# A change to a kernel

A Trainium2 kernel in raw Bass. Each change is traced through the code before it is run; then its result is given, and at the end why.

## The inputs

From the reference program:

~~~python
kernel_name = 'mk_gnn_ffn_d2_gnn_r8_2d706c'
~~~

The reference program's inputs, by name, type and shape:

~~~text
x: float32 [1536, 512]
src: int32 [49152]
dst: int32 [49152]
L0_gnn_img_feats: float32 [64, 36, 1024]
L0_gnn_Wf: float32 [512, 256]
L0_gnn_bf: float32 [256]
L0_gnn_Wi: float32 [1024, 256]
L0_gnn_bi: float32 [256]
L0_gnn_Wa: float32 [256, 1]
L0_gnn_ba: float32 [1]
L0_gnn_Wn: float32 [512, 512]
L0_gnn_bn: float32 [512]
L0_gnn_Wim: float32 [1024, 512]
L0_gnn_bim: float32 [512]
L0_gnn_Wap: float32 [1024, 512]
L0_gnn_bap: float32 [512]
L0_ffn_router_w: float32 [512, 8]
L0_ffn_w1: float32 [8, 512, 256]
L0_ffn_b1: float32 [8, 256]
L0_ffn_w2: float32 [8, 256, 512]
L0_ffn_b2: float32 [8, 512]
L0_ffn_gamma: float32 [8, 512]
L0_ffn_beta: float32 [8, 512]
L1_gnn_w_self: float32 [512, 512]
L1_gnn_w_neigh: float32 [512, 512]
L1_gnn_bias: float32 [512]
L1_gnn_gamma: float32 [512]
L1_gnn_beta: float32 [512]
~~~

## The kernel

This version passes the check below. Parts that the changes do not touch are left out, as marked.

~~~python
from contextlib import ExitStack
import concourse.bass as bass
from concourse import mybir
ALU = mybir.AluOpType
ACT = mybir.ActivationFunctionType
F32 = mybir.dt.float32
F32R = mybir.dt.float32r
BF16 = mybir.dt.bfloat16
I32 = mybir.dt.int32
U32 = mybir.dt.uint32
U16 = mybir.dt.uint16
I16 = mybir.dt.int16
AX_X = mybir.AxisListType.X
P = 128
RSQRT_MAGIC = 1597463007.0
TOPK = 2
# ... lines 17 to 19 left out
def gnn_moe_kernel(nc, x, src, dst, img, wf, bf, wi, bi, wa, ba, wn, bn, wim, bim, wap, bap,
                   router, w1, b1, w2, b2, ffn_gamma, ffn_beta,
                   w_self, w_neigh, l1_bias, l1_gamma, l1_beta, out, xf_dram, y_dram):
    N, D = x.shape
    NB = N // P
    DC = D // P
    NJ = N // 512
    JB = 512 // P
    EC = src.shape[1]
    KI, R = img.shape[1], img.shape[2]
    PJ = wf.shape[1]
    PC = PJ // P
    NE, F = w1.shape[0], w1.shape[2]
    FC = F // P
    NCH = (N * TOPK + NE * (P - 1)) // P
    SW = 32
    LOGIT_BANKS = (0, 1, 6)
    GC = 4
    EG = EC // GC
# ... lines 39 to 44 stand in the diff
            return ctx.enter_context(nc.sbuf_tensor(name, shape, dt))
        def sem(name):
            return ctx.enter_context(nc.semaphore(name))
        ps = ctx.enter_context(nc.psum_tensor("ps", [P, 8, 512], F32))
        AX = 0
        AW = AX + NB * D
        AH = AW + NE * DC * F
        AT = AH + NB * D
        AN = AT + NB * D
# ... lines 54 to 58 left out
        rows_hi = beneath("rows_hi", AN, NB * D)[:].rearrange("p (b d) -> p b d", b=NB)
        rows_lo = [beneath(f"rows_lo{k}", a, NB * D)[:].rearrange("p (b d) -> p b d", b=NB)
                   for k, a in enumerate((AX, AW))]
        arena = sb("arena", [P, 4 * NB * D + NE * DC * F])
        def at(start, size):
            return arena[:, start:start + size]
        x_sb = at(AX, NB * D).rearrange("p (b d) -> p b d", b=NB)
        xn = at(AN, NB * D).rearrange("p (b d) -> p b d", b=NB)
        xT = at(AT, NB * D).rearrange("p (c n) -> p c n", c=DC)
        hT = at(AH, NB * D).rearrange("p (c n) -> p c n", c=DC)
        node_proj = at(AX, PC * N).rearrange("p (m n) -> p m n", m=PC)
        tanh_t = [at(AX + PC * N, PC * N).rearrange("p (m n) -> p m n", m=PC)] + [
            at(AN + k * PC * N, PC * N).rearrange("p (m n) -> p m n", m=PC) for k in range(2)]
        wi_sb = at(AH, KI * PJ).rearrange("p (k n) -> p k n", k=KI)
        wim_sb = at(AH + KI * PJ, KI * D).rearrange("p (k n) -> p k n", k=KI)
        wf_sb = at(AW, DC * PJ).rearrange("p (k n) -> p k n", k=DC)
        wn_sb = at(AW + DC * PJ, DC * D).rearrange("p (k n) -> p k n", k=DC)
        wap_sb = at(AW + DC * (PJ + D), 2 * DC * D).rearrange("p (k n) -> p k n", k=2 * DC)
        w1_sb = at(AW, NE * DC * F)
        w2_sb = at(AH, NE * FC * D)
        w2_cut = NB * D // (FC * D)
        b1_row = at(AH + NE * FC * D, NE * F)
        b2_row = at(AH + NE * FC * D + NE * F, NE * D)
        gamma_row = at(AH + NE * FC * D + NE * F + NE * D, NE * D)
        y_top = at(AT, TOPK * NB * D).rearrange("p (k b d) -> p k b d", k=TOPK, b=NB)
        ws_sb = at(AW + NB * D, DC * D).rearrange("p (k n) -> p k n", k=DC)
        wg_sb = at(AW, DC * D).rearrange("p (k n) -> p k n", k=DC)
        xn3 = at(AW, NB * D).rearrange("p (b d) -> p b d", b=NB)
        assert NB * D + DC * D <= NE * DC * F
        assert AH + NE * FC * D + NE * F + 2 * NE * D <= AN + NB * D
        counts = sb("counts", [P, NB, N], U16)
        work_r = beneath("work_r", 0, 6656)
        work = sb("work", [P, 6656])
# ... lines 92 to 102 left out
        def pair_rows(start, n):
            return at(start, n * OC // 2).bitcast(I16).rearrange("p (n c) -> p n c", c=OC)
        num_win = pair_rows(AH, WW)
        oh_win = [pair_rows(AH + (k + 1) * WW * OC // 2, WW).bitcast(BF16) for k in range(4)]
        oh_lo = [pair_rows((AW, AH - DC * PJ)[k // 2] + (k % 2) * P * OC // 2, P).bitcast(BF16) for k in range(4)]
        assert P * OC == DC * PJ and 5 * WW * OC // 2 <= NB * D and DC * (2 * PJ + 3 * D) <= NE * DC * F
        att = work[:, 0:NB * R].rearrange("p (b r) -> p b r", b=NB)
        region_col = work[:, 0:3 * R].rearrange("p (b r) -> p b r", b=3)
        logits_T = at(AN, N)
# ... lines 112 to 114 left out
        out_t = work[:, 2048:2048 + 2 * D].rearrange("p (b d) -> p b d", b=2)
        gate_T = work[:, 0:N]
        xs = work[:, 0:1024].rearrange("p (b d) -> p b d", b=2)
        xb = work[:, 1024:2048].rearrange("p (b d) -> p b d", b=2)
        xsT = work[:, 2048:3072].rearrange("p (b c n) -> p b c n", b=2, c=DC)
        hb = work[:, 3072:3072 + 2 * F].rearrange("p (b f) -> p b f", b=2)
        hbT = work[:, 3584:3584 + 2 * F].rearrange("p (b c n) -> p b c n", b=2, c=FC)
        yt = work[:, 4096:5120].rearrange("p (b d) -> p b d", b=2)
# ... lines 123 to 129 stand in the diff
        nib_pos = work[:, 3776:3776 + NB * 3].rearrange("p (b c) -> p b c", b=NB)
        mark = work[:, 3840:3840 + NB]
        is_shl = work[:, 3856:3856 + NB]
        is_shr = work[:, 3872:3872 + NB]
        not_shl = work[:, 3888:3888 + NB]
        val_f = work[:, 3904:3904 + NB]
        val_i = work[:, 3920:3920 + NB].bitcast(I32)
        sa_i = work[:, 3936:3936 + NB].bitcast(I32)
        shl_i = work[:, 3952:3952 + NB].bitcast(I32)
        shr_i = work[:, 3968:3968 + NB].bitcast(I32)
        shl_f = work[:, 3984:3984 + NB]
        shr_f = work[:, 4000:4000 + NB]
        res_i = work[:, 4016:4016 + NB].bitcast(I32)
        out_ni = work[:, 4032:4032 + 2 * NB].rearrange("p (b k) -> p b k", b=NB).bitcast(I32)
        out_nf = work[:, 4064:4064 + 2 * NB].rearrange("p (b k) -> p b k", b=NB)
        out_oh = work[:, 4096:4096 + NB * 32].rearrange("p (b k i) -> p b k i", b=NB, k=2)
        amp = work[:, 4480:4480 + NB]
# ... lines 147 to 158 left out
        iota_f = sb("iota_f", [P, P])
# ... lines 160 to 162 left out
        first_key = sb("first_key", [P, 16])
# ... lines 164 to 171 left out
        row_bias = sb("row_bias", [P, D])
        img_bias = sb("img_bias", [P, PC, R])
        img_ctx = work[:, 4608:4608 + D]
        stats = sb("stats", [P, NB, 6])
        mv = sb("mv", [P, NB, 2])
        var_e = sb("var_e", [P, NB])
        rstd = sb("rstd", [P, NB])
        nt_a = sb("nt_a", [P, NB])
        nt_b = sb("nt_b", [P, NB])
# ... lines 181 to 186 left out
        rw_sb = sb("rw_sb", [P, DC, NE])
        logits = sb("logits", [P, NB, NE])
# ... lines 189 to 193 left out
        gates = sb("gates", [P, TOPK, NB])
# ... lines 195 to 220 left out
        x_in = [sem(f"x_in{g}") for g in range(XG)]
# ... lines 222 to 225 left out
        x_again = [sem(f"x_again{g}") for g in range(XG)]
# ... lines 227 to 229 left out
        l1w_in = sem("l1w_in")
# ... lines 231 to 249 left out
        xn_ready = sem("xn_ready")
        tr_ps = sem("tr_ps")
        tr_sb = sem("tr_sb")
# ... lines 253 to 283 left out
        agg_sb = sem("agg_sb")
        out_ps = sem("out_ps")
        out_read = sem("out_read")
        router_ps = sem("router_ps")
# ... lines 288 to 310 left out
        y_out = [sem(f"y_out{i}") for i in range(2)]
        y_top_in = [sem(f"y_top_in{b}") for b in range(NB)]
        yv_ready = sem("yv_ready")
        es_ready = sem("es_ready")
        em_ready = sem("em_ready")
# ... lines 316 to 321 stand in the diff
        TR_XF = TR_ATT + NJ
        TR_GATE = TR_XF + NB
        TR_X3 = TR_GATE + NJ
        xb_dram = x.rearrange("(b p) d -> p b d", p=P)
        out_dram = out.rearrange("(b p) d -> p b d", p=P)
        block = ctx.enter_context(nc.Block())
        @block.sync
        def _(sp):
            sp.dma_start(src_i, src).then_inc(edges_in, 16)
            sp.dma_start(dst_i, dst).then_inc(edges_in, 16)
            for g in range(XG):
                sp.dma_start(x_sb[:, g * GB:(g + 1) * GB, :], xb_dram[:, g * GB:(g + 1) * GB, :]).then_inc(x_in[g], 16)
# ... lines 334 to 345 left out
            sp.dma_start(row_bias[:], bap.partition_broadcast(P)).then_inc(gnnw_in, 16)
            sp.dma_start(rw_sb[:], router.rearrange("(k p) n -> p k n", p=P)).then_inc(gnnw_in, 16)
            sp.dma_start(beta_sb[:], ffn_beta).then_inc(gnnw_in, 16)
            sp.wait_ge(agg_ps, DC * NJ)
            for g in range(XG):
                sp.dma_start(x_sb[:, g * GB:(g + 1) * GB, :], xb_dram[:, g * GB:(g + 1) * GB, :]).then_inc(
# ... lines 352 to 358 left out
            sp.wait_ge(xn_ready, 2 * NB)
            sp.dma_start(xf_dram.rearrange("(b p) d -> p b d", p=P), xn).then_inc(xf_out, 16)
            sp.wait_ge(router_ps, 1)
# ... lines 362 to 366 left out
            def store(j, b):
                sp.wait_ge(yg_ready, j + 1)
                sp.dma_start(y_dram[bass.ds(j * P, P), :], yu[:, b, :]).then_inc(y_out[b], 16)
# ... lines 370 to 374 left out
            sp.dma_start(ws_sb, w_self.rearrange("(k p) n -> p k n", p=P)).then_inc(l1w_in, 16)
            sp.dma_start(row_bias[:], l1_bias.partition_broadcast(P)).then_inc(l1w_in, 16)
            sp.wait_ge(xs_ps, NCH)
            sp.wait_ge(xb_ready, NCH)
            sp.dma_start(l1g_row, l1_gamma.partition_broadcast(P)).then_inc(l1w_in, 16)
            sp.dma_start(l1b_row, l1_beta.partition_broadcast(P)).then_inc(l1w_in, 16)
            sp.wait_ge(agg_ps, 2 * DC * NJ)
            sp.dma_start(wg_sb, w_neigh.rearrange("(k p) n -> p k n", p=P)).then_inc(wg_in, 16)
            for b in range(NB):
                sp.wait_ge(fin_ready, b + 1)
                sp.dma_start(out_dram[:, b, :], x_sb[:, b, :]).then_inc(out_done, 16)
# ... lines 386 to 389 left out
        def _(pool):
# ... lines 391 to 406 left out
            def gather(j):
# ... lines 408 to 414 left out
                pool.indirect_dma_start(out=xs[:, j % 2, :], out_offset=None, in_=xf_dram,
                                        in_offset=bass.IndirectOffsetOnAxis(tok[:, j:j + 1], 0)
                                        ).then_inc(xs_in[j % 2], 16)
            def scale(j):
                e = pool.value_load(chunk_e[0:1, j:j + 1], min_val=0, max_val=NE - 1)
                pool.wait_ge(yu_ready, j + 1)
                pool.tensor_tensor(yu[:, j % 2, :], yu[:, j % 2, :], gamma_row[:, bass.ds(e * D, D)],
                                   ALU.mult).then_inc(yg_ready, 1)
            gather(0)
            for j in range(NCH):
# ... lines 425 to 432 left out
                pool.tensor_tensor(xb[:, j % 2, :], xs[:, j % 2, :], b2_row[:, bass.ds(e * D, D)],
                                   ALU.add).then_inc(xb_ready, 1)
                if j >= 3:
                    scale(j - 3)
            for j in range(NCH - 3, NCH):
                scale(j)
            for i in range(2):
                pool.wait_ge(y_out[i], 16 * ((NCH + 1 - i) // 2))
            pool.wait_ge(yg_ready, NCH)
            for b in range(NB):
                for k in range(TOPK):
                    pool.indirect_dma_start(out=y_top[:, k, b, :], out_offset=None, in_=y_dram,
                                            in_offset=bass.IndirectOffsetOnAxis(slot_i[:, k, b:b + 1].bitcast(U32), 0)
                                            ).then_inc(y_top_in[b], 16)
            for b in range(NB):
                pool.wait_ge(hi_ready, b + 1)
# ... lines 449 to 454 stand in the diff
            pe.wait_ge(img_in, 80)
            for m in range(PC):
                for k in range(KI):
                    last = mm(ps[:, 0, m * R:(m + 1) * R], wi_sb[:, k, m * P:(m + 1) * P], img_sb[:, k, :],
                              start=(k == 0), stop=(k == KI - 1))
            last.then_inc(img_ps, 1)
            for k in range(KI):
                last = mm(ps[0:R, 1, :], img_sb[:, k, :], wim_sb[:, k, :], start=(k == 0), stop=(k == KI - 1))
            last.then_inc(img_ps, 1)
            def turn(t, pieces):
                if t >= 2:
                    pe.wait_ge(tr_sb, t - 1)
                if TR_H1 + 2 <= t < TR_ATT + 2:
                    pe.wait_ge(lo_ready, t - TR_H1 - 1)
                for to, fr in pieces:
                    last = nc.tensor.transpose(to, fr, ident[0:fr.shape[0], 0:fr.shape[0]])
                last.then_inc(tr_ps, 1)
            def turn_rows(t0, rows, ready, n0):
                for b in range(NB):
                    pe.wait_ge(ready, n0 + b + 1)
                    bank = ps[:, 6 + (t0 + b) % 2, :]
                    turn(t0 + b, [(bank[:, c * P:(c + 1) * P], rows[:, b, c * P:(c + 1) * P]) for c in range(DC)])
            pe.wait_ge(consts_ready, 9)
            turn_rows(TR_X, xn, xn_ready, 0)
            pe.wait_ge(edges_f, 1)
            pe.wait_ge(img_bias_ready, 1)
            mm(ps[:, 0, 0:EG], row0[:], dst_f[:, 0:EC:GC], start=True, stop=True).then_inc(base_ps, 1)
            pe.wait_ge(attw_in, 48)
            pe.wait_ge(tr_sb, TR_X + NB)
            for t in range(PC * NJ):
# ... lines 485 to 487 left out
                for k in range(DC):
                    last = mm(ps[:, 2 + t % 4, :], wf_sb[:, k, m * P:(m + 1) * P], xT[:, k, j * 512:(j + 1) * 512],
# ... lines 490 to 493 left out
            mm(ps[:, 1, 0:1], ones_bf[:], outside_bf[:], start=True, stop=True).then_inc(outside_ps, 1)
# ... lines 495 to 554 left out
            mm(ps[:, 1, 0:1], ones_bf[:], over_bf[:], start=True, stop=True).then_inc(over_ps, 1)
            for b in range(NB):
                pe.wait_ge(h1_sb, DC * (b // JB + 1))
                bank = ps[:, 6 + (TR_H1 + b) % 2, :]
                turn(TR_H1 + b, [(bank[:, c * P:(c + 1) * P], hT[:, c, b * P:(b + 1) * P]) for c in range(DC)])
            pe.wait_ge(att_ready, 1)
            for j in range(NJ):
                bank = ps[0:R, 6 + (TR_ATT + j) % 2, :]
# ... lines 563 to 565 left out
            def add_rest(layer, j):
                for s in range(NB):
# ... lines 568 to 571 left out
                    else:
                        pe.wait_ge(lo_ready, NB + s + 1)
                        mm(ps[:, 6 + j % 2, :], ones_r, cf_rest[:, n % 2, :], start=False, stop=False)
                    for m in range(DC):
                        for rows in (rows_hi, rows_lo[layer]):
                            last = mm(ps[:, (j * DC + m) % 6, :], rows[:, s, m * P:(m + 1) * P], cf_rest[:, n % 2, :],
                                      start=False, stop=False)
                    last.then_inc(rest_used, 1)
            def aggregate(layer):
                for j in range(NJ):
                    if layer == 1:
                        if j < 2:
                            pe.wait_ge(tr_sb, TR_X3 + NB)
                        else:
                            pe.wait_ge(deg_read, j - 1)
                    for m in range(DC):
                        t = (layer * NJ + j) * DC + m
                        if t >= 6 and (layer == 0 or j * DC + m >= 6):
                            pe.wait_ge(agg_sb, t - 5)
                    for s in range(NB):
# ... lines 592 to 598 left out
                        for m in range(DC):
                            bank = ps[:, (j * DC + m) % 6, :]
                            mm(bank, rows_hi[:, s, m * P:(m + 1) * P], cf[:, n % 3, :], start=(s == 0), stop=False)
                            last = mm(bank, rows_lo[layer][:, s, m * P:(m + 1) * P], cf[:, n % 3, :], start=False,
# ... lines 603 to 605 left out
                        if layer == 1:
                            last = mm(ps[:, 6 + j % 2, :], ones_r, cf[:, n % 3, :], start=(s == 0),
                                      stop=(s == NB - 1))
                        last.then_inc(cf_used, 1)
                    if layer == 0:
                        for m in range(DC):
                            mm(ps[:, (j * DC + m) % 6, :], img_ctx[0:R, m * P:(m + 1) * P],
# ... lines 613 to 637 stand in the diff
                   sel_bf[:, (NB - 1 - s) * NE:(2 * NB - 1 - s) * NE], start=(s == 0), stop=(s == NB - 1))
            for b in range(NB):
                last = mm(ps[:, 2, 0:NE], ones_bf[:], sel_bf[:, (NB - 1 + b) * NE:(NB + b) * NE],
                          start=(b == 0), stop=(b == NB - 1))
            last.then_inc(pos_ps, 1)
            for n in range(TOPK * NB):
                pe.wait_ge(slot_oh, n + 1)
                mm(ps[:, 3, 0:2 * SW], lo_oh[:, n % 2, :], hi_oh[:, n % 2, :],
                   start=(n == 0), stop=(n == TOPK * NB - 1)).then_inc(slot_ps, 1)
            pe.wait_ge(gatew_ready, 1)
            for j in range(NJ):
                bank = ps[0:NE, 6 + (TR_GATE + j) % 2, :]
                turn(TR_GATE + j, [(bank[:, i * P:(i + 1) * P], gate_w[:, 0, j * JB + i, :]) for i in range(JB)])
            pe.wait_ge(tr_sb, TR_GATE + NJ)
            for b in range(NB):
                if b >= 2:
                    pe.wait_ge(beta_read, b - 1)
                mm(ps[:, 4 + b % 2, :], gate_T[0:NE, b * P:(b + 1) * P], beta_sb[:], start=True,
# ... lines 656 to 669 left out
            def hidden(j, b, free):
# ... lines 671 to 674 left out
                for k in range(DC):
                    last = mm(ps[:, b, 0:F], xsT[:, b, k, :], w1_sb[:, bass.ds(e * (DC * F) + k * F, F)],
# ... lines 677 to 716 left out
            pe.wait_ge(l1w_in, 64)
            pe.wait_ge(agg_sb, 2 * DC * NJ)
            pe.wait_ge(deg_read, NJ)
            def own(b):
                if b >= 8:
                    pe.wait_ge(l1_read, b - 7)
# ... lines 723 to 727 left out
            for b in range(NB):
# ... lines 729 to 731 left out
                last.then_inc(l1_ps, 1)
# ... lines 733 to 735 left out
        def _(act):
            def evac(to, fr):
                return nc.scalar.activation(to, fr, ACT.Copy)
            def evac_turned(t0, to, rows=P):
                for b in range(NB):
                    act.wait_ge(tr_ps, t0 + b + 1)
                    evac(to(b), ps[:, 6 + (t0 + b) % 2, :].rearrange("p (c n) -> p c n", c=DC)).then_inc(tr_sb, 1)
# ... lines 743 to 781 left out
            for j in range(NJ):
                t = TR_ATT + j
                act.wait_ge(tr_ps, t + 1)
                evac(attT[0:R, j * 512:(j + 1) * 512], ps[0:R, 6 + t % 2, :]).then_inc(tr_sb, 1)
            for t in range(DC * NJ):
                j, m = t // DC, t % DC
                act.wait_ge(agg_ps, t + 1)
                nc.scalar.activation(xT[:, m, j * 512:(j + 1) * 512], ps[:, (j * DC + m) % 6, :], ACT.Identity,
                                     bias=bim_sb[:, m:m + 1]).then_inc(agg_sb, 1)
# ... lines 791 to 793 left out
            for j in range(NJ):
                t = TR_GATE + j
                act.wait_ge(tr_ps, t + 1)
                evac(gate_T[0:NE, j * 512:(j + 1) * 512], ps[0:NE, 6 + t % 2, :]).then_inc(tr_sb, 1)
# ... lines 798 to 827 left out
            for b in range(NB):
                act.wait_ge(xn_ready, 2 * NB + b + 1)
                evac(rows_hi[:, b, :], xn3[:, b, :]).then_inc(hi_ready, 1)
                act.wait_ge(tr_ps, TR_X3 + b + 1)
                evac(xT[:, :, b * P:(b + 1) * P], ps[:, 6 + (TR_X3 + b) % 2, :].rearrange(
                    "p (c n) -> p c n", c=DC)).then_inc(tr_sb, 1)
        @block.vector
        def _(dve):
            order = [0]
            v = nc.vector
            def link(ins):
                order[0] += 1
                ins.then_inc(dve_order, 1)
                dve.wait_ge(dve_order, order[0])
# ... lines 842 to 852 stand in the diff
                link(last)
                link(v.tensor_scalar(var_e[:, g0:g1], mv[:, g0:g1, 1], GNN_EPS, None, ALU.add))
                rsqrt(rstd[:, g0:g1], var_e[:, g0:g1], nt_a[:, g0:g1])
            def normalise(g0, g1, to=xn):
                for b in range(g0, g1):
                    last = v.bn_stats(stats[:, b, :], x_sb[:, b, :])
                link(last)
                row_scales(g0, g1)
                for b in range(g0, g1):
                    v.tensor_scalar(to[:, b, :], x_sb[:, b, :], mv[:, b, 0:1], rstd[:, b:b + 1],
                                    ALU.subtract, ALU.mult).then_inc(xn_ready, 1)
            dve.wait_ge(consts_ready, 9)
            v.tensor_copy(iota_f[:], iota_i[:])
            v.tensor_copy(first_key[:], key_i[:])
# ... lines 867 to 871 left out
            for g in range(XG):
                dve.wait_ge(x_in[g], 16)
                normalise(g * GB, (g + 1) * GB)
            dve.wait_ge(img_in, 80)
            link(v.tensor_tensor(bfi_sum[:], bfi[:, 0, :], bfi[:, 1, :], ALU.add))
            dve.wait_ge(img_ps, 2)
            for m in range(PC):
                last = v.tensor_scalar(img_bias[:, m, :], ps[:, 0, m * R:(m + 1) * R], bfi_sum[:, m:m + 1], None,
                                       ALU.add)
# ... lines 881 to 883 left out
            v.tensor_scalar(edge_t.bitcast(I32), src_i, 7, None, ALU.logical_shift_right)
            link(v.tensor_scalar(edge_u.bitcast(I32), src_i, P - 1, None, ALU.bitwise_and))
# ... lines 886 to 890 left out
            link(v.tensor_tensor(edge_u.rearrange("p (g c) -> p g c", c=GC), dst_f.rearrange("p (g c) -> p g c", c=GC),
                                 base_f[:].unsqueeze(2).to_broadcast([P, EG, GC]), ALU.subtract))
            v.tensor_reduce(outside[:, 0:1], edge_u, AX_X, ALU.max)
            v.tensor_reduce(outside[:, 1:2], edge_u, AX_X, ALU.min)
            link(v.scalar_tensor_tensor(out=win_16[:], in0=edge_t.bitcast(I32), scalar=float(WIN), in1=edge_u,
                                        op0=ALU.mult, op1=ALU.add))
            link(v.tensor_scalar(outside[:, 0:1], outside[:, 0:1], WIN - 0.5, None, ALU.is_gt))
# ... lines 898 to 906 left out
            def window_add(g, u):
# ... lines 908 to 911 left out
                v.tensor_tensor(at_base, at_base, ps[:, 2 + u % 4, 0:WW].rearrange("p (b w) -> p b w", w=WIN),
                                ALU.add).then_inc(win_bank_free, 1)
            def sum_region(r, u):
                v.tensor_scalar(region_col[:, u, :], iota_f[:, 0:R], iota_f[:, bass.ds(r, 1)], None, ALU.is_equal)
                dve.wait_ge(scaled_sb, r + 1)
                v.scalar_tensor_tensor(out=tanh_t[u][:, 1, :], in0=tanh_t[u][:, 1, :], scalar=wa_sb[:, 1:2],
                                       in1=tanh_t[u][:, 0, :], op0=ALU.mult, op1=ALU.add).then_inc(sum_ready, 1)
# ... lines 919 to 922 left out
            v.memset(nt_b[:, 0:1], 0.0).then_inc(win_bank_free, 4)
# ... lines 924 to 926 left out
            v.tensor_copy(num_win, iota_n[:, 0:WW].unsqueeze(2).to_broadcast([P, WW, OC])).then_inc(num_ready, 1)
# ... lines 928 to 942 left out
            def edge_rows(k, c, b):
                v.tensor_scalar(oh_src[:, b, :], iota_n[:, 0:2 * P], src_k[:, bass.ds(c, 1)], None, ALU.is_equal)
                v.tensor_scalar(oh_dst[:, b, :], iota_n, dst_f[:, bass.ds(c, 1)], None,
                                ALU.is_equal).then_inc(edge_oh, 1)
            n_loose = dve.value_load(loose[0:1, 0:1], min_val=0, max_val=P)
            with dve.If(n_loose > 0):
                for k in range(NB // 2):
                    v.tensor_scalar(src_k, src_i, float(-2 * P * k), None, ALU.add).then_inc(src_k_ready, 1)
# ... lines 951 to 965 left out
            v.memset(nt_b[:, 0:1], 0.0).then_inc(counts_ready, 1)
            dve.wait_ge(attw_in, 48)
            dve.wait_ge(logits_turned, 1)
            link(v.tensor_scalar(att, ps[:, 0, 0:NB * R].rearrange("p (b r) -> p b r", b=NB), ba_sb[:, 0:1], None,
                                 ALU.add))
            link(v.tensor_reduce(att_red, att, AX_X, ALU.max))
            v.tensor_tensor(att, att, att_red.unsqueeze(2).to_broadcast([P, NB, R]),
                            ALU.subtract).then_inc(att_shift, 1)
            dve.wait_ge(counts_ready, 1)
            link(v.tensor_reduce(count_max[:], counts[:], mybir.AxisListType.XY, ALU.max))
            v.tensor_scalar(over_bf[:], count_max[:], float(EXACT), None, ALU.is_gt).then_inc(over_flag, 1)
            dve.wait_ge(att_exp, 1)
            link(v.tensor_reduce(att_red, att, AX_X, ALU.add))
            link(v.reciprocal(att_inv, att_red))
            v.tensor_tensor(att, att, att_inv.unsqueeze(2).to_broadcast([P, NB, R]),
                            ALU.mult).then_inc(att_ready, 1)
            dve.wait_ge(over_ps, 1)
            v.tensor_copy(over[:], ps[:, 1, 0:1]).then_inc(over_ready, 1)
            for b in range(NB):
                dve.wait_ge(tr_sb, TR_H1 + b + 1)
                v.tensor_tensor(rows_lo[0][:, b, :], ps[:, 6 + (TR_H1 + b) % 2, :], rows_hi[:, b, :].bitcast(F32),
                                ALU.subtract).then_inc(lo_ready, 1)
            dve.wait_ge(over_ready, 1)
            n_over = dve.value_load(over[0:1, 0:1], min_val=0, max_val=P)
            def rest_tiles(layer, j):
                for s in range(NB):
# ... lines 992 to 997 left out
                    v.tensor_tensor(cf_rest[:, n % 2, :], span, cf_rest[:, n % 2, :].bitcast(F32),
                                    ALU.subtract).then_inc(rest_ready, 1)
# ... lines 1000 to 1009 left out
                count_tiles(0, j, 0, NB)
            dve.wait_ge(gnnw_in, 112)
            for b in range(NB):
                if b % GB == 0:
                    dve.wait_ge(x_again[b // GB], 16)
# ... lines 1015 to 1027 stand in the diff
            for b in range(NB):
                last = v.max_index(top_i[:, b, :], top_v[:, b, :], logits[:, b, :])
            v.tensor_tensor(gate_d[:], top_v[:, :, 1], top_v[:, :, 0], ALU.subtract).then_inc(gate_diff, 1)
            link(last)
            for k in range(TOPK):
                last = v.tensor_copy(top_f[:, k, :], top_i[:, :, k])
            link(last)
            for k in range(TOPK):
                last = v.tensor_tensor(sel[:, k], iota_f[:, 0:NE].unsqueeze(1).to_broadcast([P, NB, NE]),
                                       top_f[:, k, :].unsqueeze(2).to_broadcast([P, NB, NE]), ALU.is_equal)
            link(last)
            v.tensor_tensor(sel_bf[:, (NB - 1) * NE:].rearrange("p (b e) -> p b e", e=NE), sel[:, 0], sel[:, 1],
                            ALU.add).then_inc(sel_ready, 1)
            dve.wait_ge(gate_exp, 1)
            link(v.tensor_scalar(gate_d[:], gate_e[:], 1.0, None, ALU.add))
            link(v.reciprocal(gates[:, 0, :], gate_d[:]))
            link(v.tensor_tensor(gates[:, 1, :], gates[:, 0, :], gate_e[:], ALU.mult))
            for k in range(TOPK):
                last = v.tensor_tensor(gate_w[:, k], sel[:, k], gates[:, k, :].unsqueeze(2).to_broadcast([P, NB, NE]),
                                       ALU.mult)
            link(last)
            v.tensor_tensor(gate_w[:, 0], gate_w[:, 0], gate_w[:, 1], ALU.add).then_inc(gatew_ready, 1)
            dve.wait_ge(pos_ps, 1)
            link(v.tensor_scalar(cnt_i[:], ps[:, 2, 0:NE], float(P - 1), None, ALU.add))
            link(v.tensor_scalar(cnt_i[:], cnt_i[:], 7, 7, ALU.logical_shift_right, ALU.logical_shift_left))
            link(v.tensor_copy(cnt_f[:], cnt_i[:]))
            link(v.tensor_tensor_scan(end_f[:], one_f[:], cnt_f[:], 0.0, ALU.mult, ALU.add))
            link(v.tensor_tensor(off_f[:], end_f[:], cnt_f[:], ALU.subtract))
            link(v.tensor_tensor(pos[:], ps[:, 1, 0:NB * NE].rearrange("p (b e) -> p b e", e=NE),
                                 off_f[:].unsqueeze(1).to_broadcast([P, NB, NE]), ALU.add))
            for k in range(TOPK):
                link(v.tensor_tensor(pos_t[:], sel[:, k], pos[:], ALU.mult))
                link(v.tensor_reduce(slot_f[:, k, :], pos_t[:], AX_X, ALU.add))
            link(v.tensor_copy(slot_i[:], slot_f[:]))
            v.tensor_scalar(slot_hi[:], slot_i[:], 7, None, ALU.logical_shift_right)
            link(v.tensor_scalar(slot_lo[:], slot_i[:], P - 1, None, ALU.bitwise_and))
            v.tensor_copy(slot_hf[:], slot_hi[:])
            link(v.tensor_copy(slot_lf[:], slot_lo[:]))
            link(v.tensor_scalar(chunk_ef[:], iota_f[:, 0:SW], float(P), None, ALU.mult))
            link(v.tensor_tensor(chunk_ge, chunk_ef[:].unsqueeze(2).to_broadcast([P, SW, NE]),
                                 end_f[:].unsqueeze(1).to_broadcast([P, SW, NE]), ALU.is_ge))
            link(v.tensor_reduce(chunk_ef[:], chunk_ge, AX_X, ALU.add))
            v.tensor_scalar(chunk_e[:], chunk_ef[:], float(NE - 1), None, ALU.min).then_inc(tok_ready, 1)
            for b in range(NB):
                for k in range(TOPK):
                    n = b * TOPK + k
# ... lines 1074 to 1078 left out
                    v.tensor_scalar(hi_oh[:, n % 2, SW:2 * SW], iota_f[:, 0:SW], slot_hf[:, k, b:b + 1],
                                    block_col[:, b:b + 1], ALU.is_equal, ALU.mult).then_inc(slot_oh, 1)
            dve.wait_ge(slot_ps, TOPK * NB)
# ... lines 1082 to 1084 left out
            for b in range(NB):
                dve.wait_ge(beta_ps, b + 1)
                v.tensor_tensor(x_sb[:, b, :], x_sb[:, b, :], ps[:, 4 + b % 2, :], ALU.add).then_inc(beta_read, 1)
            def hidden_bias(j, b, free):
# ... lines 1089 to 1092 left out
                v.tensor_tensor(hb[:, b, :], ps[:, b, 0:F], b1_row[:, bass.ds(e * F, F)], ALU.add).then_inc(hid_sb, 1)
            def residual(j, b):
                dve.wait_ge(y_ps, j + 1)
                dve.wait_ge(xb_ready, j + 1)
                v.tensor_tensor(yt[:, b, :], ps[:, 2 + b, :], xb[:, b, :], ALU.add).then_inc(yt_ready, 1)
                dve.wait_ge(yt_ready, j + 1)
                v.bn_stats(e_stats[:, b, :], yt[:, b, :]).then_inc(es_ready, 1)
                dve.wait_ge(es_ready, j + 1)
                v.memset(nt_b[:, 0:1], 0.0)
                v.bn_aggr(e_mv[:, b, 0:2], e_stats[:, b, :]).then_inc(em_ready, 1)
                dve.wait_ge(em_ready, j + 1)
                v.tensor_scalar(e_mv[:, b, 2:3], e_mv[:, b, 1:2], EXPERT_EPS, None, ALU.add).then_inc(yv_ready, 1)
            def scaled(j, b, half):
# ... lines 1106 to 1108 left out
                v.scalar_tensor_tensor(out=e_mv[:, b, 5:6], in0=e_mv[:, b, 4:5], scalar=e_mv[:, b, 4:5],
                                       in1=e_mv[:, b, 2:3], op0=ALU.mult, op1=ALU.mult).then_inc(er_ready, 1)
                dve.wait_ge(er_ready, 4 * j + 2)
                v.tensor_scalar(e_mv[:, b, 6:7], e_mv[:, b, 5:6], -0.5, 1.5, ALU.mult, ALU.add).then_inc(er_ready, 1)
                dve.wait_ge(er_ready, 4 * j + 3)
                v.tensor_tensor(e_mv[:, b, 7:8], e_mv[:, b, 6:7], e_mv[:, b, 4:5], ALU.mult).then_inc(er_ready, 1)
# ... lines 1115 to 1117 left out
                v.tensor_scalar(yu[:, b, :], yt[:, b, :], e_mv[:, b, 0:1], e_mv[:, b, 7:8],
                                ALU.subtract, ALU.mult).then_inc(yu_ready, 1)
# ... lines 1120 to 1132 left out
                    scaled(2 * i + (2 + u), u, i + 1)
                    residual(2 * i + (3 + u), 1 - u)
            hidden_bias(NCH - 1, 0, NCH - 2)
            scaled(NCH - 3, 0, (NCH - 3) // 2)
            residual(NCH - 2, 1)
# ... lines 1138 to 1150 stand in the diff
                link(v.tensor_scalar(deg_inv, ps[:, 6 + j % 2, :], 1.0, None, ALU.max))
                v.reciprocal(deg_inv, deg_inv).then_inc(deg_read, 1)
                dve.wait_ge(deg_read, j + 1)
                for m in range(DC):
                    t = (NJ + j) * DC + m
                    dve.wait_ge(agg_ps, t + 1)
                    v.tensor_tensor(hT[:, m, j * 512:(j + 1) * 512], ps[:, (j * DC + m) % 6, :], deg_inv,
                                    ALU.mult).then_inc(agg_sb, 1)
            for j in range(NJ):
                count_tiles(1, j, 0, 3)
                if j >= 1:
# ... lines 1162 to 1229 stand in the diff
    import concourse.bacc as bacc
    from concourse import mybir as mb
    from concourse.bass_utils import run_bass_kernel_spmd as run
    def cols(a):
        return np.asarray(a).reshape(-1, 128).T
# ... lines 1235 to 1257 left out
    for i, (shape, dtype) in enumerate(_OUTS):
# ... lines 1259 to 1265 left out
~~~

## The check

Each version is built for the chip and then run in the instruction-level simulator with its race detector on. The run must end, and the outputs must be finite and agree with the reference within bounds. A version can fail by a data race, a semaphore race, a deadlock, NaN or inf, wrong values, a read of memory that it has not written, or a refusal by the build. The simulator fills memory that was never written with NaN and refuses most reads of bytes that still belong to an earlier tile.

## Change 1, to the kernel above

~~~diff
--- before.py
+++ after.py
@@ -39,6 +39,8 @@
     WIN = 24
     XG = 3
     GB = NB // XG
+    OB = 3
+    L1_GROUPS = ((0, 3), (3, 6), (6, 9), (9, 11), (11, 12))
     assert 3 * EG == 8 * R and R % 3 == 0 and PC == 2 and NCH <= SW and D == 512 and N % 512 == 0 and NCH == 31
     with ExitStack() as ctx:
         def sb(name, shape, dt=F32):
@@ -123,7 +125,6 @@
         yu = work[:, 5120:6144].rearrange("p (b d) -> p b d", b=2)
         l1g_row = work[:, 0:D]
         l1b_row = work[:, D:2 * D]
-        h_t = work[:, 2 * D:3 * D]
         deg_inv = work[:, 3 * D:4 * D]
         hot = work[:, 3072:3072 + NB * 48].rearrange("p (b c) -> p b c", b=NB)
         nib = work[:, 3712:3712 + NB * 3].rearrange("p (b c) -> p b c", b=NB)
@@ -316,6 +317,9 @@
         er_ready = sem("er_ready")
         l1_ps = sem("l1_ps")
         l1_read = sem("l1_read")
+        gamma_done = sem("gamma_done")
+        beta_done = sem("beta_done")
+        alu_ready = sem("alu_ready")
         fin_ready = sem("fin_ready")
         out_done = sem("out_done")
         TR_X, TR_H1, TR_ATT = 0, NB, 2 * NB
@@ -449,6 +453,16 @@
                 pool.wait_ge(tr_ps, TR_X3 + b + 1)
                 pool.tensor_tensor(rows_lo[1][:, b, :], xn3[:, b, :], rows_hi[:, b, :].bitcast(F32),
                                    ALU.subtract).then_inc(lo_ready, 1)
+            pool.wait_ge(l1w_in, 64)
+            def add_beta(g0, g1):
+                for b in range(g0, g1):
+                    pool.wait_ge(gamma_done, b + 1)
+                    pool.tensor_tensor(xn[:, b, :], xn[:, b, :], l1b_row, ALU.add).then_inc(beta_done, 1)
+            for n, (g0, g1) in enumerate(L1_GROUPS):
+                add_beta(g0, g1)
+                pool.wait_ge(alu_ready, n + 1)
+                for b in range(g0, g1):
+                    pool.tensor_tensor(x_sb[:, b, :], x_sb[:, b, :], xn[:, b, :], ALU.add).then_inc(fin_ready, 1)
         @block.tensor
         def _(pe):
             mm = nc.tensor.matmul
@@ -613,25 +627,33 @@
                                attT[0:R, j * 512:(j + 1) * 512], start=False, stop=True).then_inc(agg_ps, 1)
             pe.wait_ge(tr_sb, TR_ATT + NJ)
             aggregate(0)
-            for b in range(NB):
-                if b % JB == 0:
-                    pe.wait_ge(agg_sb, DC * (b // JB + 1))
-                if b == 0:
-                    pe.wait_ge(agg_sb, DC * NJ)
+            def turn_group(g):
+                for b in range(g * OB, (g + 1) * OB):
+                    pe.wait_ge(xn_ready, NB + b + 1)
+                    bank = ps[:, 6 + (TR_XF + b) % 2, :]
+                    turn(TR_XF + b, [(bank[:, c * P:(c + 1) * P], xn[:, b, c * P:(c + 1) * P]) for c in range(DC)])
+            def route_group(g):
+                for b in range(g * OB, (g + 1) * OB):
+                    pe.wait_ge(tr_sb, TR_XF + b + 1)
+                    for k in range(DC):
+                        last = mm(ps[:, 4, b * NE:(b + 1) * NE], xT[:, k, b * P:(b + 1) * P], rw_sb[:, k, :],
+                                  start=(k == 0), stop=(k == DC - 1))
+                return last
+            pe.wait_ge(agg_sb, DC * NJ)
+            for b in range(NB):
                 if b >= 4:
                     pe.wait_ge(out_read, b - 3)
                 for k in range(2 * DC):
                     rows = xT[:, k, b * P:(b + 1) * P] if k < DC else hT[:, k - DC, b * P:(b + 1) * P]
                     last = mm(ps[:, b % 4, :], rows, wap_sb[:, k, :], start=(k == 0), stop=(k == 2 * DC - 1))
                 last.then_inc(out_ps, 1)
-            turn_rows(TR_XF, xn, xn_ready, NB)
-            pe.wait_ge(tr_sb, TR_XF + NB)
-            pe.wait_ge(out_read, NB)
-            for b in range(NB):
-                for k in range(DC):
-                    last = mm(ps[:, 0, b * NE:(b + 1) * NE], xT[:, k, b * P:(b + 1) * P], rw_sb[:, k, :],
-                              start=(k == 0), stop=(k == DC - 1))
-            last.then_inc(router_ps, 1)
+                if b % OB == 1 and b > 2 * OB:
+                    route_group(b // OB - 2)
+                if b % OB == OB - 1 and b > OB:
+                    turn_group(b // OB - 1)
+            route_group(NB // OB - 2)
+            turn_group(NB // OB - 1)
+            route_group(NB // OB - 1).then_inc(router_ps, 1)
             pe.wait_ge(sel_ready, 1)
             for s in range(NB):
                 mm(ps[:, 1, 0:NB * NE], before_bf[:] if s == 0 else ones_bf[:],
@@ -842,11 +864,10 @@
             def rsqrt(to, var, tmp):
                 link(v.tensor_scalar(tmp.bitcast(I32), var.bitcast(I32), 1, None, ALU.logical_shift_right))
                 link(v.tensor_scalar(to.bitcast(I32), tmp.bitcast(I32), -1.0, RSQRT_MAGIC, ALU.mult, ALU.add))
-                for _ in range(4):
+                for _ in range(3):
                     link(v.tensor_tensor(tmp, to, to, ALU.mult))
-                    link(v.tensor_tensor(tmp, tmp, var, ALU.mult))
-                    link(v.tensor_scalar(tmp, tmp, -0.5, 1.5, ALU.mult, ALU.add))
-                    link(v.tensor_tensor(to, to, tmp, ALU.mult))
+                    link(v.scalar_tensor_tensor(out=tmp, in0=tmp, scalar=-0.5, in1=var, op0=ALU.mult, op1=ALU.mult))
+                    link(v.scalar_tensor_tensor(out=to, in0=tmp, scalar=1.5, in1=to, op0=ALU.add, op1=ALU.mult))
             def row_scales(g0, g1):
                 for b in range(g0, g1):
                     last = v.bn_aggr(mv[:, b, :], stats[:, b, :])
@@ -1015,13 +1036,12 @@
                 dve.wait_ge(out_ps, b + 1)
                 v.tensor_tensor(out_t[:, b % 2, :], ps[:, b % 4, :], row_bias[:], ALU.add).then_inc(out_read, 1)
                 dve.wait_ge(out_read, b + 1)
-                last = v.scalar_tensor_tensor(out=x_sb[:, b, :], in0=out_t[:, b % 2, :], scalar=0.0,
-                                              in1=x_sb[:, b, :], op0=ALU.max, op1=ALU.add)
-            link(last)
-            for g in range(XG):
-                normalise(g * GB, (g + 1) * GB)
+                link(v.scalar_tensor_tensor(out=x_sb[:, b, :], in0=out_t[:, b % 2, :], scalar=0.0,
+                                            in1=x_sb[:, b, :], op0=ALU.max, op1=ALU.add))
+                if b % OB == OB - 1:
+                    normalise(b + 1 - OB, b + 1)
             dve.wait_ge(router_ps, 1)
-            link(v.tensor_copy(logits[:].rearrange("p b e -> p (b e)"), ps[:, 0, 0:NB * NE]))
+            link(v.tensor_copy(logits[:].rearrange("p b e -> p (b e)"), ps[:, 4, 0:NB * NE]))
             for b in range(NB):
                 last = v.max(top_v[:, b, :], logits[:, b, :])
             link(last)
@@ -1138,13 +1158,16 @@
             scaled(NCH - 2, 1, (NCH - 2) // 2)
             residual(NCH - 1, 0)
             scaled(NCH - 1, 0, (NCH - 1) // 2)
-            for b in range(NB):
-                dve.wait_ge(y_top_in[b], 16 * TOPK)
+            for g in range(NB // OB):
                 for k in range(TOPK):
-                    link(v.scalar_tensor_tensor(out=x_sb[:, b, :], in0=y_top[:, k, b, :], scalar=gates[:, k, b:b + 1],
-                                                in1=x_sb[:, b, :], op0=ALU.mult, op1=ALU.add))
-            for g in range(XG):
-                normalise(g * GB, (g + 1) * GB, xn3)
+                    for b in range(g * OB, (g + 1) * OB):
+                        if k == 0:
+                            dve.wait_ge(y_top_in[b], 16 * TOPK)
+                        last = v.scalar_tensor_tensor(out=x_sb[:, b, :], in0=y_top[:, k, b, :],
+                                                      scalar=gates[:, k, b:b + 1], in1=x_sb[:, b, :],
+                                                      op0=ALU.mult, op1=ALU.add)
+                    link(last)
+                normalise(g * OB, (g + 1) * OB, xn3)
             v.tensor_copy(ones_r, ones_bf[:]).then_inc(ones_r_ready, 1)
             def mean_span(j):
                 dve.wait_ge(cf_used, (NJ + j + 1) * NB)
@@ -1162,68 +1185,76 @@
                     mean_span(j - 1)
                 count_tiles(1, j, 3, NB)
             mean_span(NJ - 1)
+            def alu_step(g0, g1):
+                n = g1 - g0
+                hot_g = hot[:, g0:g1].rearrange("p b (g i) -> p (b g) i", i=16)
+                nib_g = nib[:, g0:g1].rearrange("p b c -> p (b c)")
+                pos_g = nib_pos[:, g0:g1].rearrange("p b c -> p (b c)")
+                (is_hot, shl_on, shr_on, shl_off, num_f, num_i, shift_i, left_i, right_i, left_f, right_f, whole_i,
+                 twice) = [t[:, g0:g1] for t in (mark, is_shl, is_shr, not_shl, val_f, val_i, sa_i, shl_i, shr_i, shl_f,
+                                                 shr_f, res_i, amp)]
+                link(v.tensor_scalar(hot[:, g0:g1], xn[:, g0:g1, 64:112], 0.5, None, ALU.is_gt))
+                link(v.tensor_tensor(hot_g, hot_g, first_key[:].unsqueeze(1).to_broadcast([P, n * 3, 16]), ALU.mult))
+                link(v.tensor_reduce(nib_g, hot_g, AX_X, ALU.max))
+                link(v.tensor_scalar(pos_g, nib_g, 0.0, None, ALU.is_gt))
+                link(v.tensor_scalar(nib_g, nib_g, -1.0, 16.0, ALU.mult, ALU.add))
+                link(v.tensor_tensor(nib_g, nib_g, pos_g, ALU.mult))
+                v.tensor_scalar(is_hot, xn[:, g0:g1, 0], 0.5, None, ALU.is_gt)
+                v.tensor_scalar(shl_on, xn[:, g0:g1, 39], 0.5, None, ALU.is_gt)
+                link(v.tensor_scalar(shr_on, xn[:, g0:g1, 40], 0.5, None, ALU.is_gt))
+                link(v.scalar_tensor_tensor(out=num_f, in0=nib[:, g0:g1, 1], scalar=16.0, in1=nib[:, g0:g1, 0],
+                                            op0=ALU.mult, op1=ALU.add))
+                v.tensor_copy(num_i, num_f)
+                link(v.tensor_copy(shift_i, nib[:, g0:g1, 2]))
+                v.tensor_tensor(left_i, num_i, shift_i, ALU.logical_shift_left)
+                link(v.tensor_tensor(right_i, num_i, shift_i, ALU.logical_shift_right))
+                link(v.tensor_scalar(left_i, left_i, 255, None, ALU.bitwise_and))
+                v.tensor_copy(left_f, left_i)
+                v.tensor_copy(right_f, right_i)
+                link(v.tensor_scalar(shl_off, shl_on, -1.0, 1.0, ALU.mult, ALU.add))
+                link(v.tensor_tensor(shr_on, shr_on, shl_off, ALU.mult))
+                v.tensor_tensor(shl_on, shl_on, is_hot, ALU.mult)
+                link(v.tensor_tensor(shr_on, shr_on, is_hot, ALU.mult))
+                v.tensor_tensor(left_f, left_f, shl_on, ALU.mult)
+                v.tensor_tensor(right_f, right_f, shr_on, ALU.mult)
+                link(v.tensor_tensor(twice, shl_on, shr_on, ALU.add))
+                v.tensor_scalar(twice, twice, 2.0, None, ALU.mult)
+                link(v.tensor_tensor(num_f, left_f, right_f, ALU.add))
+                link(v.tensor_scalar(num_f, num_f, 0.0, 255.0, ALU.max, ALU.min))
+                link(v.tensor_copy(whole_i, num_f))
+                v.tensor_scalar(out_ni[:, g0:g1, 0], whole_i, 15, None, ALU.bitwise_and)
+                link(v.tensor_scalar(out_ni[:, g0:g1, 1], whole_i, 4, None, ALU.logical_shift_right))
+                link(v.tensor_copy(out_nf[:, g0:g1], out_ni[:, g0:g1]))
+                for k in range(2):
+                    last = v.tensor_tensor(out_oh[:, g0:g1, k, :], iota_f[:, 0:16].unsqueeze(1).to_broadcast([P, n, 16]),
+                                           out_nf[:, g0:g1, k].unsqueeze(2).to_broadcast([P, n, 16]), ALU.is_equal)
+                link(last)
+                oh = out_oh[:, g0:g1].rearrange("p b k i -> p b (k i)")
+                link(v.tensor_tensor(oh, oh, twice.unsqueeze(2).to_broadcast([P, n, 32]), ALU.mult))
+                v.tensor_tensor(xn[:, g0:g1, 128:160], xn[:, g0:g1, 128:160], oh, ALU.add).then_inc(alu_ready, 1)
             dve.wait_ge(l1w_in, 64)
-            for b in range(NB):
-                dve.wait_ge(l1_ps, b + 1)
-                v.tensor_tensor(xn[:, b, :], ps[:, b % 8, :], row_bias[:], ALU.add).then_inc(l1_read, 1)
-                dve.wait_ge(l1_read, b + 1)
-                v.bn_stats(stats[:, b, :], xn[:, b, :])
-            link(v.memset(nt_b[:], 0.0))
-            row_scales(0, NB)
-            for b in range(NB):
-                link(v.tensor_scalar(h_t, xn[:, b, :], mv[:, b, 0:1], rstd[:, b:b + 1], ALU.subtract, ALU.mult))
-                link(v.tensor_tensor(h_t, h_t, l1g_row, ALU.mult))
-                link(v.tensor_tensor(h_t, h_t, l1b_row, ALU.add))
-                link(v.scalar_tensor_tensor(out=x_sb[:, b, :], in0=h_t, scalar=0.0, in1=x_sb[:, b, :],
-                                            op0=ALU.max, op1=ALU.add))
-            for g in range(XG):
-                normalise(g * GB, (g + 1) * GB)
-            dve.wait_ge(xn_ready, 4 * NB)
-            link(v.tensor_scalar(hot, xn[:, :, 64:112], 0.5, None, ALU.is_gt))
-            link(v.tensor_tensor(hot.rearrange("p b (g i) -> p (b g) i", i=16),
-                                 hot.rearrange("p b (g i) -> p (b g) i", i=16),
-                                 first_key[:].unsqueeze(1).to_broadcast([P, NB * 3, 16]), ALU.mult))
-            nib_f = nib.rearrange("p b c -> p (b c)")
-            nib_pf = nib_pos.rearrange("p b c -> p (b c)")
-            link(v.tensor_reduce(nib_f, hot.rearrange("p b (g i) -> p (b g) i", i=16), AX_X, ALU.max))
-            link(v.tensor_scalar(nib_pf, nib_f, 0.0, None, ALU.is_gt))
-            link(v.tensor_scalar(nib_f, nib_f, -1.0, 16.0, ALU.mult, ALU.add))
-            link(v.tensor_tensor(nib_f, nib_f, nib_pf, ALU.mult))
-            v.tensor_scalar(mark, xn[:, :, 0], 0.5, None, ALU.is_gt)
-            v.tensor_scalar(is_shl, xn[:, :, 39], 0.5, None, ALU.is_gt)
-            link(v.tensor_scalar(is_shr, xn[:, :, 40], 0.5, None, ALU.is_gt))
-            link(v.scalar_tensor_tensor(out=val_f, in0=nib[:, :, 1], scalar=16.0, in1=nib[:, :, 0],
-                                        op0=ALU.mult, op1=ALU.add))
-            v.tensor_copy(val_i, val_f)
-            link(v.tensor_copy(sa_i, nib[:, :, 2]))
-            v.tensor_tensor(shl_i, val_i, sa_i, ALU.logical_shift_left)
-            link(v.tensor_tensor(shr_i, val_i, sa_i, ALU.logical_shift_right))
-            link(v.tensor_scalar(shl_i, shl_i, 255, None, ALU.bitwise_and))
-            v.tensor_copy(shl_f, shl_i)
-            v.tensor_copy(shr_f, shr_i)
-            link(v.tensor_scalar(not_shl, is_shl, -1.0, 1.0, ALU.mult, ALU.add))
-            link(v.tensor_tensor(is_shr, is_shr, not_shl, ALU.mult))
-            v.tensor_tensor(is_shl, is_shl, mark, ALU.mult)
-            link(v.tensor_tensor(is_shr, is_shr, mark, ALU.mult))
-            v.tensor_tensor(shl_f, shl_f, is_shl, ALU.mult)
-            v.tensor_tensor(shr_f, shr_f, is_shr, ALU.mult)
-            link(v.tensor_tensor(amp, is_shl, is_shr, ALU.add))
-            v.tensor_scalar(amp, amp, 2.0, None, ALU.mult)
-            link(v.tensor_tensor(val_f, shl_f, shr_f, ALU.add))
-            link(v.tensor_scalar(val_f, val_f, 0.0, 255.0, ALU.max, ALU.min))
-            link(v.tensor_copy(res_i, val_f))
-            v.tensor_scalar(out_ni[:, :, 0], res_i, 15, None, ALU.bitwise_and)
-            link(v.tensor_scalar(out_ni[:, :, 1], res_i, 4, None, ALU.logical_shift_right))
-            link(v.tensor_copy(out_nf, out_ni))
-            for k in range(2):
-                last = v.tensor_tensor(out_oh[:, :, k, :], iota_f[:, 0:16].unsqueeze(1).to_broadcast([P, NB, 16]),
-                                       out_nf[:, :, k].unsqueeze(2).to_broadcast([P, NB, 16]), ALU.is_equal)
-            link(last)
-            oh = out_oh.rearrange("p b k i -> p b (k i)")
-            link(v.tensor_tensor(oh, oh, amp.unsqueeze(2).to_broadcast([P, NB, 32]), ALU.mult))
-            link(v.tensor_tensor(xn[:, :, 128:160], xn[:, :, 128:160], oh, ALU.add))
-            for b in range(NB):
-                v.tensor_tensor(x_sb[:, b, :], x_sb[:, b, :], xn[:, b, :], ALU.add).then_inc(fin_ready, 1)
+            for n, (g0, g1) in enumerate(L1_GROUPS):
+                for b in range(g0, g1):
+                    dve.wait_ge(l1_ps, b + 1)
+                    v.tensor_tensor(xn[:, b, :], ps[:, b % 8, :], row_bias[:], ALU.add).then_inc(l1_read, 1)
+                    dve.wait_ge(l1_read, b + 1)
+                    last = v.bn_stats(stats[:, b, :], xn[:, b, :])
+                link(last)
+                row_scales(g0, g1)
+                for b in range(g0, g1):
+                    last = v.tensor_scalar(xn[:, b, :], xn[:, b, :], mv[:, b, 0:1], rstd[:, b:b + 1],
+                                           ALU.subtract, ALU.mult)
+                link(last)
+                for b in range(g0, g1):
+                    v.tensor_tensor(xn[:, b, :], xn[:, b, :], l1g_row, ALU.mult).then_inc(gamma_done, 1)
+                for b in range(g0, g1):
+                    dve.wait_ge(beta_done, b + 1)
+                    last = v.scalar_tensor_tensor(out=x_sb[:, b, :], in0=xn[:, b, :], scalar=0.0, in1=x_sb[:, b, :],
+                                                  op0=ALU.max, op1=ALU.add)
+                link(last)
+                normalise(g0, g1)
+                dve.wait_ge(xn_ready, 3 * NB + g1)
+                alu_step(g0, g1)
 _OUTS = [((1536, 512), 'float32')]
 def kernel(**inputs):
     import numpy as np
~~~

### Trace

1. The hunks, in order.
 - Constants `OB = 3` and `L1_GROUPS` (12 blocks).
 - `h_t` removed from `work`.
 - Semaphores `gamma_done`, `beta_done`, `alu_ready`.
 - Pool tail: beta add on `xn`, final add into `x_sb`, `fin_ready`.
 - PE: output projection (banks 0 to 3) interleaved with the turns of `xn` (banks 6, 7) and router matmuls, now bank 4; `out_read, NB` wait removed.
 - `rsqrt`: three steps, fused.
 - DVE: `normalise` inside the projection loop; logits read from bank 4.
 - DVE: `y_top` accumulation in groups of three, each followed by `normalise(..., xn3)`.
 - DVE tail: layer-1 norm and ALU step per group, on slices of `work`.

2. Shapes. D = 512 and NCH == 31 are asserted; the output has 1536 rows, so N = 1536, NB = 12, DC = 4, NJ = 3, JB = 4, GB = 4. OB = 3 gives four groups. `L1_GROUPS` covers 0..12 without gap or overlap.

3. Does the PE interleave lock up? b = 0..3 need nothing from DVE; b = 4 and 5 need `out_read` 1 and 2. At b = 5, `turn_group(0)` waits `xn_ready` 13..15, which DVE gives after `out_ps` 3, already issued. b = 7 runs `route_group(0)`, b = 8 `turn_group(1)` (needs `out_ps` 6), b = 10 `route_group(1)`, b = 11 `turn_group(2)`. The tail runs `route_group(2)`, `turn_group(3)`, `route_group(3)`. Every group occurs once, turns in increasing t as `tr_sb` needs. The printed waits form no cycle. The ACT lines 791 to 793, which must evacuate these turns, are left out.

4. Is `xT` overwritten while the projection reads it? The turn of block b lands in columns b*128 of each c, the columns that projection b read. That matmul precedes the turn on PE, and DVE waited `out_ps` b + 1 before the `xn_ready` on which the turn waits. Ordered.

5. Bank 4. Aggregation used banks 0 to 5; `pe.wait_ge(agg_sb, DC * NJ)` means ACT has read them all. Each router group of four matmuls ends before the next `start` in bank 4, and groups use disjoint columns, so clearing the bits (the Trainium skill's PSUM page: the whole bank's bits, not its data) harms no finished sum. DVE copies bank 4 after `router_ps`, and the beta matmul into bank 4 comes after PE's `sel_ready` wait. The same wait, given by DVE after its twelve `out_read` writes, replaces the removed one for bank 1.

6. `rsqrt`: tmp = to², tmp = -0.5·tmp·var, to = (tmp + 1.5)·to. This is Newton's step. The starting guess is within about 3.5 %, and three steps take it to fp32 accuracy. Each op is linked. Values hold.

7. `normalise(b + 1 - OB, b + 1)` follows a linked `x_sb` write of the last block, and earlier blocks were each linked. It overwrites the `AN` bytes held by `rows_hi`, whose last layer-0 reader precedes `out_ps` 1. `xn_ready` still counts 12 per pass.

8. `y_top` hunk. In the printed layout `y_top = at(AT, TOPK * NB * D)` as (k b d): k = 0 at AT, k = 1 at AT + 6144 = AN. DVE now does blocks 0 to 2 for k = 0 and 1, then `normalise(0, 3, xn3)`, raising `xn_ready` to 27 before it waits for `y_top_in[3]`. Which consumers does that release early?

9. ACT waits `xn_ready, 2 * NB + b + 1`, for b = 0 that is 25. Then `evac(rows_hi[:, b, :], ...)` writes AN + b*512 .. +511, the bytes of `y_top[:, 1, b]`. DVE has read exactly this block before normalising it. No conflict there.

10. ACT next waits `tr_ps, TR_X3 + b + 1` and writes `xT[:, :, b * P:(b + 1) * P]`. `xT = at(AT, NB * D)` is (c n) with n = 1536. For b = 0 the writes start at AT + 0, AT + 1536, AT + 3072, AT + 4608, 128 columns each. In `y_top[:, 0, :, :]` a block is 512 wide: 1536 is block 3, 3072 block 6, 4608 block 9. So the first evacuation overwrites the first 128 columns of blocks 3, 6 and 9 of the k = 0 expert rows.

11. Has DVE read these? Before the change every `y_top` read preceded the first `xn3` normalise, so `xn_ready` 25 covered all of them. Now block 3 is read in group 1, block 6 in group 2, block 9 in group 3, after `xn_ready` 25..27. The group-1 reads `in0=y_top[:, k, b, :]` have no wait on `tr_sb` or on ACT, and ACT's wait covers group 0 only. The Pool DMAs that fill blocks 3, 6 and 9 are likewise covered only by `y_top_in[b]`, which ACT does not wait on in the printed loop.

12. Could something else order them? PE's turn of block 0 is in left-out lines (677 to 716). `turn_rows` as printed waits `ready, n0 + b + 1`, a per-block threshold, and for these turns `turn` waits only `tr_sb`. A stronger wait there, such as one on `ones_r_ready`, which DVE raises after the last group, would close it; none is printed before the turns. `aggregate(1)` itself waits only for `tr_sb, TR_X3 + NB`. On the printed lines ACT's write and DVE's read of AT + 1536.. are unordered. ACT and DVE run in parallel, as the Trainium skill's architecture page says, with only semaphores between them. Finding: a data race in the arena.

13. If the schedule is unlucky, DVE sums transposed activations, giving finite wrong values; the race itself is met earlier.

14. Layer-1 tail, Pool side. `add_beta` waits `gamma_done` b + 1, DVE waits `beta_done` b + 1 before reading `xn`. Each semaphore has one in-order producer. All operands are SBUF, legal for Pool. Group 0: gamma 3, beta 3, ReLU add, normalise, `alu_ready` 1, Pool final add, `fin_ready` 3. Pool may still run group 0 while DVE writes blocks 3..5; the blocks are disjoint. No cycle: DVE's group 1 needs Pool to finish group 0's final add, which needs only `alu_ready` 1.

15. ALU slices: for (0, 3), `hot_g` is [P, 9, 16], `nib_g` [P, 9]; for (11, 12), [P, 3, 16]. `xn_ready` waited is 36 + g1, matching the fourth pass. Dependent ops are linked. `hot` starts at 3072, clear of the gamma and beta rows at 0..1023. PE's `own(b)` waits `l1_read` b - 7 for its bank; groups (0,3), (3,6), (6,9) raise it in order. Closed.

16. Weighing. The projection interleave and the tail close. The grouped `xn3` normalise releases the `xT` evacuation while later blocks of `y_top` in the same bytes are still being fetched and read. The only relief would be an unseen stronger wait before the turns. The forecast is a data race.

Verdict before the run: it fails with a data race (chance of passing: 12 in 100).

### Result

The version failed with a data race.

~~~text
RaceCondition: Single-core race (core 0)
WRITE(arena) without proper synchronization with prior op READ(arena) which is DVE instruction #1053, but this WRITE is only synchronized with DVE instructions through #1050.
Prior Instruction I-7366 : DVE TensorScalarPtr wait:S[y_top_in3]>=32 out=[dt.float32@arena_set+1536:[[32768, 128], [1, 512]]] in=[dt.float32@arena_set+22016:[[32768, 128], [1, 512]], dt.float32@gates_set+3:[[24, 128], [1, 1]], dt.float32@arena_set+1536:[[32768, 128], [1, 512]]] op0=AluOpType.mult reverse0=False op1=AluOpType.add reverse1=False apply_transpose=False is_tensor_scalar_addr=False is_scalar_tensor_tensor=True is_tensor_tensor_scan=False negate_second_output=False 
Current Instruction I-5317 : ACT Activation wait:S[tr_ps]>=43 out=[dt.float32@arena_set+20480:[[32768, 128], [1536, 4], [1, 128]]] in=[dt.float32@ps_set+3072:[[4096, 128], [1, 512]], 0, 1, 0] func=ActivationFunctionType.Copy  update:S[tr_sb]++1
~~~

## Trying a fix

Steps 9 to 12 found this fault. With `AT` = 20480, the message's DVE read at 22016 is `y_top[:, 0, 3, :]`. The ACT write from 20480, after `tr_ps` 43, is the evacuation of turn `TR_X3`, whose second run is at 22016. A repair must hold every `xT` write until DVE's last `y_top` read.

~~~diff
--- before.py
+++ after.py
@@ -851,4 +851,5 @@
                 act.wait_ge(xn_ready, 2 * NB + b + 1)
                 evac(rows_hi[:, b, :], xn3[:, b, :]).then_inc(hi_ready, 1)
+            for b in range(NB):
                 act.wait_ge(tr_ps, TR_X3 + b + 1)
                 evac(xT[:, :, b * P:(b + 1) * P], ps[:, 6 + (TR_X3 + b) % 2, :].rearrange(
~~~

ACT now makes all `rows_hi` copies first; the last waits for `xn_ready` 36, given after every `y_top` read. Each copy still writes only its own block's k = 1 bytes. DVE reaches 36 needing only `y_top_in`, whose DMAs Pool issues before its `hi_ready` waits, so no cycle forms; PE merely stalls on `tr_sb`. Increment totals stay the same. The main risk is a fault in the new tail, which the race may have hidden. Chance of passing: 85 in 100.

The patched version passed the check.

The run confirms that the patch clears the race and that the tail holds in the simulator; it was not run on a chip. It cures the fault by giving up the overlap of early `xT` evacuations, and the turns behind them, with later `y_top` groups. "A repair must hold every `xT` write until DVE's last `y_top` read" is false: k = 1 shares no bytes with `xT`, and separate bytes for k = 0 would also do.

## Why change 1 failed

The deciding rule is the Trainium skill's architecture page's: the engines run in parallel, and only semaphores order their accesses. The overlap itself comes from the code. Before the change, every linked `y_top` read preceded the first `normalise(..., xn3)`, so ACT's wait for `xn_ready` 25 covered them all. A chip could be harmed: nothing keeps ACT from overwriting part of block 3, 6 or 9 before DVE reads it.

The trace in hindsight. Steps 10 and 11 decided it, by the right cause.

Step 12 is false where `aggregate(1)` "itself waits only for `tr_sb, TR_X3 + NB`": the printed loop also waits `pe.wait_ge(deg_read, j - 1)` for j = 2 and `agg_sb, t - 5` once j·DC + m reaches 6. The finding does not rest on it.

The doubt in step 12, whether PE's left-out turn lines carry a stronger wait, is settled: the message shows ACT's write synchronised with DVE only through #1050. Step 3 left ACT's evacuation of the `TR_XF` turns open; the patched version contains that interleave, so its simulator run accepts it. The wrong sums of step 13 were not seen in any run.

To carry over. When a pass over all blocks is split into groups that signal early, check every buffer written by the engines so released against the blocks that later groups still read, using each view's own strides: one block of a transposed view touches several blocks of a row view.
